# A change to a kernel

A Trainium2 kernel in raw Bass. Each change is traced through the code before it is run; then its result is given, and at the end why.

## The inputs

The reference program's inputs, by name, type and shape:

~~~text
x: float32 [16, 64, 64, 96]
L0_conv_W1: float32 [384, 96]
L0_conv_b1: float32 [384]
L0_conv_W2: float32 [96, 384]
L0_conv_b2: float32 [96]
L0_conv_coef: float32 [384, 3]
L1_conv_W_in: float32 [384, 96]
L1_conv_conv_w: float32 [192, 3]
L1_conv_conv_b: float32 [192]
L1_conv_W_x: float32 [38, 192]
L1_conv_W_dt: float32 [192, 6]
L1_conv_b_dt: float32 [192]
L1_conv_A_log: float32 [192, 16]
L1_conv_D: float32 [192]
L1_conv_W_out: float32 [96, 192]
~~~

## The kernel

This version passes the check below. Parts that the changes do not touch are left out, as marked.

~~~python
from contextlib import ExitStack
import numpy as np
import concourse.bass as bass
from concourse import mybir
F32 = mybir.dt.float32
BF16 = mybir.dt.bfloat16
ALU = mybir.AluOpType
ACT = mybir.ActivationFunctionType
NS, HH, WW, C = 16, 64, 64, 96
L = HH * WW
GROUP = 3
HID = 384
NF = HID // 128
GW, GH = 100, 98
NB = GW // 4
BC = 4 * GH
DI, DSTATE, RANK = 192, 16, 6
T = 512
NC8 = L // T
NJ, NQ = DI // 32, DSTATE // 4
NU = NJ * NQ
NG = NU // 3
NHC, NAV, NHS = 6, 8, 6
XB_H = 8
LEAD = 2
RING = 3
BATCH = 8
OUT_AT = 20
AT = {
    "pe": dict(pb=1, red=5),
    "act": dict(xn=8, y=(18, 6), d=13, mid=23, batch=16),
    "dve": dict(),
    "pool": dict(u=23, bc=(17, 20), y=(18, 9)),
    "sp": dict(rd=(1, 2, 3, 4), ru=(7, 9, 11, 13), cs=(15, 16, 17, 18), dl=20, du=3, x1=19, out=23),
}
LAG = {"pe": 0, "act": 4, "dve": 2, "pool": 1, "sp": 1}
UNRINGED = ("SLD", "WLD", "DLD", "WARM")
BATCHED = ("X", "Z", "DBC", "DT")
def s_steps():
    out = []
    for b in range(HH // XB_H):
        out += [("ST", b), ("SA", b), ("SB", b)]
    return out
def w_steps():
    out = []
    for b in range(NB + 3):
        if b < NB:
            out.append(("W_up", b))
        if 1 <= b <= NB:
            out += [("W_f", b - 1, f) for f in range(NF)]
        if b >= 3 and (b % 2 == 0 or b == NB + 2):
            out.append(("W_dn", (b - 3) // 2))
        if 2 <= b <= NB + 1:
            out.append(("W_2", b - 2))
    return out
def d_steps():
    return [(h, k) for k in range(NC8) for h in ("D_lo", "D_hi")]
W_HEAD = 72
S_LAST, W_FIRST, W_LAST, D_FIRST, D_LAST = 86, 106, 91, 101, 136
X_AT, Z_AT, DBC_AT, DT_AT = (10, 7), (11, 11), 15, 18
KEEP_FREE = tuple(range(9, 11))
PE_US = {"ST": 0.45, "SA": 0.70, "SB": 0.70, "W_up": 0.70, "W_f": 0.71, "W_2": 2.10, "W_dn": 0.75, "D_lo": 1.20, "D_hi": 1.20,
         "X": 2.72, "Z": 0.92, "DBC": 1.82, "DT": 0.50, "OUT": 2.70, "WARM": 0.215}
PE_PB, PE_RED = 0.22, 1.00
WARM_TO = 4.8
OFFSET = {"S": 2, "D": 1}
def even(steps, lo, hi):
    free = [p for p in range(lo, hi + 1) if p % NU not in KEEP_FREE]
    return [(free[i * len(free) // len(steps)], st) for i, st in enumerate(steps)]
def loads(lo, hi, rows):
    load = {}
    for p in range(lo, hi + 1):
        load[p] = PE_PB * (p % 3 == AT["pe"]["pb"]) + PE_RED * ((p - AT["pe"]["red"]) % 3 == 0)
    for p, st in rows:
        if lo <= p <= hi:
            load[p] += PE_US.get(st[0], 0.2)
    return load
def level(steps, lo, hi, rows):
    load = loads(lo, hi, rows)
    groups = {}
    for p in range(lo, hi + 1):
        groups.setdefault((p - 1) // 3, []).append(p)
    for limit in range(300, 1200, 5):
        out, todo = [], list(steps)
        for slots in groups.values():
            room = limit / 100 * len(slots) / 3 - sum(load[p] for p in slots)
            share = room / len(slots)
            for i, p in enumerate(slots):
                while (todo and p % NU not in KEEP_FREE and room >= PE_US[todo[0][0]] / 2
                       and room > share * (len(slots) - 1 - i)):
                    room -= PE_US[todo[0][0]]
                    out.append((p, todo.pop(0)))
        if not todo:
            return out
    raise ValueError("the steps find no place")
def warm(rows):
    load = loads(0, NC8 * NU - 1, rows)
    out = []
    for p in range(3, NC8 * NU, 3):
        short = WARM_TO - load[p] - load[p - 1] - load[p - 2]
        out += [(p, ("WARM", p, i)) for i in range(int(short / PE_US["WARM"]))]
    return out
def mamba_rows(k, z_only=False):
    at = k * NU
    rows = [(at + Z_AT[t], ("Z", k, t)) for t in range(2)]
    if not z_only:
        rows += [(at + X_AT[t], ("X", k, t)) for t in range(2)] + [(at + DBC_AT, ("DBC", k))]
        rows += [(at + DT_AT, ("DT", k, t)) for t in range(2)]
    return rows
def stage_rows(s, w_head, w_tail, d, beside=()):
    rows, w = [], w_steps()
    if s:
        rows += [(0, ("SLD", 0))] + even(s_steps(), 3, S_LAST) + [(S_LAST + 5, ("SG1", 0)), (S_LAST + 10, ("SG2", 0))]
    if d:
        rows += [(D_FIRST - 6, ("DLD", 0)), (D_FIRST - 2, ("DG", 0))] + even(d_steps(), D_FIRST, D_LAST)
        rows += [(D_LAST + 5, ("DG1", 0)), (D_LAST + 10, ("DG2", 0))]
    if w_tail:
        rows += level(w[W_HEAD:], 0, W_LAST, rows + list(beside))
    if w_head:
        rows += [(S_LAST + 4, ("WLD", 0)), (W_FIRST - 3, ("WG", 0))] + even(w[:2], W_FIRST - 8, W_FIRST - 6)
        rows += level(w[2:W_HEAD], W_FIRST, NC8 * NU - 1, rows + list(beside))
    return rows
def padded(rows):
    rows = sorted(rows, key=lambda r: r[0])
    n = sum(st[0] not in UNRINGED for _, st in rows)
    return rows + [(rows[-1][0], ("PAD", i)) for i in range(-n % RING)]
def plan_of(kind):
    rows = []
    for k in range(NC8):
        if kind != "last" or k < NC8 - LEAD:
            rows += mamba_rows(k)
        elif k == NC8 - LEAD:
            rows += mamba_rows(k, True)
        rows.append((k * NU + OUT_AT, ("PAD", -1) if kind == "first" and k == 0 else ("OUT", k)))
    if kind == "last":
        rows.append((NC8 * NU + OUT_AT, ("OUT", NC8)))
        return padded(rows)
    rows = stage_rows(kind != "tail", kind != "tail", True, True, rows) + rows
    return padded(rows + (warm(rows) if kind != "tail" else []))
def plan_before():
    rows = [r for r in stage_rows(False, True, False, False) if r[0] > 140]
    for k in (NC8 - 2, NC8 - 1):
        rows += [r for r in mamba_rows(k) if not (k == NC8 - 2 and r[1][0] == "Z")]
    return padded(rows)
def head_before():
    return [st for p, st in stage_rows(True, True, False, False) if 90 <= p <= 140]
def alone(*streams):
    rows = []
    for steps in streams:
        rows += [(i / len(steps), st) for i, st in enumerate(steps)]
    return padded(rows)
def build(nc, A):
    ctx = ExitStack()
    with ctx:
        def sb(name, shape, dt=F32):
            return ctx.enter_context(nc.sbuf_tensor(name, shape, dt))
        def ps(name, shape):
            return ctx.enter_context(nc.psum_tensor(name, shape, F32))
        def sem(name):
            return ctx.enter_context(nc.semaphore(name))
        t1_d = nc.dram_tensor("t1_scratch", [NS, GW, HH * C], F32, kind="Internal").ap()
        v2_d = nc.dram_tensor("v2_scratch", [NS, HH, GW, C], F32, kind="Internal").ap()
        xt_d = nc.dram_tensor("xt_scratch", [NS, C, L], F32, kind="Internal").ap()
        x1_d = nc.dram_tensor("x1_scratch", [NS, C, L], F32, kind="Internal").ap()
        dl_d = nc.dram_tensor("delta_scratch", [2, DI, T], F32, kind="Internal").ap()
        du_d = nc.dram_tensor("deltax_scratch", [2, DI, T], F32, kind="Internal").ap()
        dc_d = nc.dram_tensor("c_scratch", [2, DSTATE, T], F32, kind="Internal").ap()
# ... lines 168 to 170 left out
        dn_w = sb("dn_w", [GW, 96])
# ... lines 172 to 192 left out
        xb = sb("xb", [128, 2, 4, C])
# ... lines 194 to 199 left out
        rr = sb("rr", [GW, 2, 4, C])
# ... lines 201 to 214 left out
        gnd = sb("gnd", [C, 2])
# ... lines 216 to 246 left out
        py = ps("py", [128, 512])
        ld_w = sem("ld_w")
        sp_passed = sem("sp_passed")
        zset = sem("zset")
        setup_v = sem("setup_v")
        setup_a = sem("setup_a")
        pe_conv = sem("pe_conv")
        cb_free = [sem(f"cb_free{i}") for i in range(RING)]
        xb_ld = [sem("xb_ld0"), sem("xb_ld1")]
        t1_st = sem("t1_st")
        t1_ld = [sem("t1_ld0"), sem("t1_ld1")]
        v2_st = [sem("v2_st0"), sem("v2_st1")]
        rr_ld = [sem("rr_ld0"), sem("rr_ld1")]
        xs_bn = sem("xs_bn")
        x1_bn = sem("x1_bn")
        dve_m = [sem("dve_ms"), sem("dve_md")]
        act_dd = sem("act_dd")
        act_v = [sem("act_vs"), sem("act_vd")]
        xt_st = sem("xt_st")
        xt_ld = [sem("xt_ld0"), sem("xt_ld1")]
        x1_st = [sem("x1_st0"), sem("x1_st1")]
        act_w = sem("act_w")
        pool_w = sem("pool_w")
        pool_s = sem("pool_s")
        pool_d = sem("pool_d")
# ... lines 272 to 290 left out
        pool_hc = sem("pool_hc")
        pe_red = sem("pe_red")
        act_y = sem("act_y")
        act_d = sem("act_d")
        pool_y = sem("pool_y")
        pool_g = sem("pool_g")
        out_st = sem("out_st")
        xtok = A["x"].rearrange("s h w c -> s (h w) c")
        otok = A["out"].rearrange("s h w c -> s (h w) c")
        def tok(ap, s, t0_, n):
            v = ap[bass.ds(s, 1), t0_:t0_ + n, :].rearrange("o t c -> (o t) c")
            return v.rearrange("(i p) c -> p i c", p=128)
        loads = [
            (up_w[:, :, :], A["up_w"]), (up_h[:, :], A["up_h"]), (dn_h[:, :], A["dn_h"]),
            (dn_w[:, :], A["dn_w"]), (ident[:, :], A["ident"]), (gavg[:, :], A["gavg"]),
            (w1t[:, :], A["W1T"]), (w2t[:, :, :], A["W2T"].rearrange("(f p) c -> p f c", p=128)),
            (g2[:, 0, :, 0:C], A["W1"].rearrange("(f p) c -> p f c", p=128)),
            (b1t[:, :], A["b1"]),
            (coef[:, :, :], A["coef"].rearrange("(f p) k -> p f k", p=128)),
# ... lines 310 to 319 left out
            (wdt[32:32 + RANK, :], A["WdtT"]), (wdt[96:96 + RANK, :], A["WdtT"]),
            (wx[:, :, 0:RANK + 2 * DSTATE], A["WxT"].rearrange("(t p) e -> p t e", p=C)),
            (wx[:, :, 96:96 + RANK], A["WxT"][:, 2 * DSTATE:2 * DSTATE + RANK].rearrange("(t p) e -> p t e", p=C)),
        ]
        N_FREE = len(loads) - 2
        HEAD = w_steps()[:W_HEAD] + [("WLD", 0), ("WG", 0)]
        SETUP_STEPS = 3
        N_SETUP = 12
        BEFORE = [alone([("SLD", 0)] + s_steps() + [("SG1", 0), ("SG2", 0)]),
                  alone([("WLD", 0), ("WG", 0)] + w_steps(), [("SLD", 0)] + s_steps()),
                  alone([("DLD", 0), ("DG", 0)] + d_steps() + [("DG1", 0), ("DG2", 0)], head_before()), plan_before()]
        FIRST, FULL, TAIL, LAST = [plan_of(kind) for kind in ("first", "full", "tail", "last")]
        LOOPS = NS - 2
        def ringed(plan):
            return sum(st[0] not in UNRINGED for _, st in plan)
        UF = ringed(FULL)
        starts = [SETUP_STEPS]
        for plan in BEFORE:
            starts.append(starts[-1] + ringed(plan))
        base_full = starts[-1]
        base_tail = base_full + LOOPS * UF
        assert ringed(FIRST) == UF and UF % RING == 0 and all(v % RING == 0 for v in starts)
        class Steps:
            def __init__(self, plan, base, thirds, s, prev=None, whole_w=False):
                self.plan, self.base, self.thirds, self.s, self.prev = plan, base, thirds, s, prev
                self.whole_w = whole_w
                self.at = {st: i for i, st in enumerate(st for _, st in plan if st[0] not in UNRINGED)}
            def find(self, st, user):
                if st in self.at and (st not in HEAD or user in HEAD or self.whole_w):
                    return self.at[st]
                before = {p: i for i, p in enumerate(p for _, p in self.prev if p[0] not in UNRINGED)}
                return before[st] - len(before)
            def sample(self, st):
                if st[0][0] == "W":
                    return self.s + (2 if st in HEAD and not self.whole_w else 1)
                return self.s + OFFSET[st[0][0]]
            def done(self, i):
                return count(pe_conv, self.base + i + 1)
            def freed(self, i):
                return count(cb_free[i % RING], self.thirds + (i // RING + 1))
            def freed_all(self, steps):
                last = [max([i for i in steps if i % RING == p], default=None) for p in range(RING)]
                return [(cb_free[p], self.freed(i)) for p, i in enumerate(last) if i is not None]
        def run(when, unit_fn, step_fn, a_fn, c_fn):
            def iteration(st, chunks, units, last=False):
                todo = list(st.plan)
                for k in chunks:
# ... lines 367 to 374 left out
                for _, step in todo:
                    step_fn(st, step)
            for plan, base, s, whole_w in zip(BEFORE[:3], starts, (-2, -1, -1), (False, True, False)):
                st = Steps(plan, base, base // RING, s, None, whole_w)
                for _, step in plan:
                    step_fn(st, step)
            iteration(Steps(BEFORE[3], starts[3], starts[3] // RING, -1, BEFORE[2]), (NC8 - 2, NC8 - 1), False)
            iteration(Steps(FIRST, base_full, base_full // RING, 0, BEFORE[3]), range(NC8), True)
            for s in range(1, LOOPS):
# ... lines 384 to 388 left out
        def count(sm, v):
            return max(v, 0)
        def ahead(s, k):
            return (s, k + LEAD) if k + LEAD < NC8 else (s + 1, k + LEAD - NC8)
        block = ctx.enter_context(nc.Block())
        @block.sync
        def _(sp):
            for dst, src in loads[:N_FREE]:
                sp.dma_start(dst, src).then_inc(ld_w, 16)
            sp.wait_ge(zset, count(zset, 3))
            sp.sem_inc(sp_passed, 1)
            for dst, src in loads[N_FREE:]:
                sp.dma_start(dst, src).then_inc(ld_w, 16)
            def load_xb(x, b):
                sp.dma_start(xb[:, b % 2], tok(xtok, x, b * T, T)).then_inc(xb_ld[b % 2], 16)
            def load_t1(w, m):
                src = t1_d[bass.ds(w, 1)].rearrange("o w f -> (o w f)").rearrange(
                    "(i p c) -> p i c", p=128, c=C)[:, 5 * m:5 * m + 5, :]
                sp.dma_start(t1r[:, m % 2], src).then_inc(t1_ld[m % 2], 16)
            def load_rr(d, m):
                src = v2_d[bass.ds(d, 1), 4 * m:4 * m + 4].rearrange("o h w c -> (o h) w c").rearrange(
                    "h w c -> w h c")
                sp.dma_start(rr[:, m % 2], src).then_inc(rr_ld[m % 2], 16)
            def load_xt(d, k):
                src = xt_d[bass.ds(d, 1), :, k * T:(k + 1) * T].rearrange("o c t -> (o c) t")
                sp.dma_start(xt[:, k % 2], src).then_inc(xt_ld[k % 2], 16)
            def step(st, key):
                name, b = key[:2]
                if name in BATCHED or name in ("OUT", "PAD", "WARM"):
                    return
                x = st.sample(key)
                i = st.at.get(key)
                if name == "SLD":
                    load_xb(x, 0)
                    load_xb(x, 1)
                if name == "WLD":
                    sp.wait_ge(t1_st, count(t1_st, (x + 1) * 128))
                    sp.sem_inc(sp_passed, 1)
                    load_t1(x, 0)
                    load_t1(x, 1)
                if name == "DLD":
                    sp.wait_ge(v2_st[0], count(v2_st[0], (x + 1) * (16 * 7)))
                    sp.sem_inc(sp_passed, 1)
                    sp.wait_ge(v2_st[1], count(v2_st[1], (x + 1) * (16 * 6)))
                    sp.sem_inc(sp_passed, 1)
                    sp.wait_ge(xt_st, count(xt_st, (x + 1) * 128))
                    sp.sem_inc(sp_passed, 1)
                    for m in range(2):
                        load_rr(x, m)
                        load_xt(x, m)
                if name == "SB":
                    for bank_free, n_free in st.freed_all([i, st.find(("SA", b), key)]):
                        sp.wait_ge(bank_free, n_free)
                        sp.sem_inc(sp_passed, 1)
                    dst = t1_d[bass.ds(x, 1), :, b * XB_H * C:(b + 1) * XB_H * C].rearrange(
                        "o w f -> (o w) f")
                    sp.dma_start(dst, t1s[:, :, :].rearrange("p h c -> p (h c)"))\
                        .then_inc(t1_st, 16)
                    if b + 2 < HH // XB_H:
# ... lines 448 to 460 left out
                    dst = v2_d[x, :, 8 * b:8 * b + rows // 16, :].rearrange("h (e w) c -> e h (w c)", w=4)
                    sp.dma_start(dst, v2s[0:rows, b % 2]).then_inc(v2_st[b % 2], 16)
                if name == "ST":
                    sp.wait_ge(cb_free[i % RING], st.freed(i))
                    sp.sem_inc(sp_passed, 1)
                    dst = xt_d[bass.ds(x, 1), :, b * T:(b + 1) * T].rearrange("o c t -> (o c) t")
                    sp.dma_start(dst, xs[:, :]).then_inc(xt_st, 16)
                if name in ("D_lo", "D_hi"):
                    m = 2 * b + (name == "D_hi")
                    if m + 2 < 2 * NC8:
                        sp.wait_ge(pe_conv, st.done(i))
                        sp.sem_inc(sp_passed, 1)
                        load_rr(x, m + 2)
                if name == "D_hi" and b + 2 < NC8:
                    load_xt(x, b + 2)
                if name == "D_hi":
                    for bank_free, n_free in st.freed_all([i, st.find(("D_lo", b), key)]):
                        sp.wait_ge(bank_free, n_free)
                        sp.sem_inc(sp_passed, 1)
                    dst = x1_d[bass.ds(x, 1), :, b * T:(b + 1) * T].rearrange("o c t -> (o c) t")
                    sp.dma_start(dst, x1s[:, b % 2]).then_inc(x1_st[b % 2], 16)
            def load_x1c(s, k):
                for p in range(2):
                    sp.wait_ge(x1_st[p], count(x1_st[p], (s + 1) * 64))
                    sp.sem_inc(sp_passed, 1)
                sp.wait_ge(act_xn, count(act_xn, (s * NC8 + k) * 2))
                sp.sem_inc(sp_passed, 1)
                src = x1_d[bass.ds(s, 1), :, k * T:(k + 1) * T].rearrange("o c t -> (o c) t")
                sp.dma_start(x1c[:, :], src).then_inc(x1c_ld, 16)
            def load_x1o(s, k):
                src = x1_d[bass.ds(s, 1), :, k * T:(k + 1) * T].rearrange("o c t -> (o c) t")
                sp.dma_start(x1o[:, :], src).then_inc(x1o_ld, 16)
            def a_part(st, k, n):
                s2, k2 = ahead(st.s, k)
# ... lines 495 to 509 left out
            def c_part(st, k, n):
                G = st.s * NC8 + k
                at = AT["sp"]
                if not ((G < -1 or G + 1 >= NS * NC8)):
                    p = (k + 1) % 2
                    if n == at["du"]:
# ... lines 516 to 533 left out
                    for r in range(4):
# ... lines 535 to 541 left out
                        if n == at["cs"][r]:
                            src = dc_d[p].rearrange("(q r) f -> r q f", r=4)[r].partition_broadcast(32)
                            sp.dma_start(cs[rows, p], src).then_inc(cs_ld[p], 16)
                if n == at["out"] and not (G < 1):
                    i = st.at[("OUT", k)]
# ... lines 547 to 562 left out
        def _(pe):
            pe.wait_ge(ld_w, count(ld_w, 16 * len(loads)))
            pe.wait_ge(setup_v, count(setup_v, 5))
            for f in range(NF):
                mm = pe.matmul(cb[0:C, 0, 0:C], g2[:, 0, f, 0:C], g2[:, 1, f, 0:C], start=(f == 0), stop=(f == NF - 1))
            mm.then_inc(pe_conv, 1)
            for f in range(NF):
                mm = pe.matmul(cb[0:C, 1, 0:1], w2t[:, f, :], fcst[:, f:f + 1], start=(f == 0), stop=(f == NF - 1))
            mm.then_inc(pe_conv, 1)
            pe.transpose(cb[0:C, 2, 0:C], ident[0:C, 0:C], ident[0:C, 0:C]).then_inc(pe_conv, 1)
            pe.wait_ge(setup_v, count(setup_v, N_SETUP))
            pe.wait_ge(setup_a, count(setup_a, 2))
            def step(st, key):
# ... lines 576 to 592 left out
                if name in BATCHED:
                    batched(st, key, bank).then_inc(pe_conv, 1)
                    return
                if name == "OUT":
                    out(st, b, bank).then_inc(pe_conv, 1)
                    return
                x = st.sample(key)
                if name == "ST":
                    pe.wait_ge(xb_ld[b % 2], count(xb_ld[b % 2], x * 64 + (b // 2 + 1) * 16))
                    for j in range(4):
                        mm = pe.transpose(bank[0:C, 128 * j:128 * j + 128], xb[:, b % 2, j, :], ident[:, :])
                elif name in ("SA", "SB"):
                    r = int(name == "SB")
                    half = slice(64 * r, 64 * r + 64)
                    mm = pe.matmul(bank[0:GW, 0:4 * C], up_w[half, r, :],
                                   xb[half, b % 2].rearrange("p i c -> p (i c)"), start=True, stop=True)
                elif name in ("SG1", "DG1"):
                    v = int(name == "DG1")
                    pe.wait_ge(dve_m[v], count(dve_m[v], x + 1))
                    mm = pe.matmul(bank[0:C, 0:1], gavg[:, :], mv[:, v, 0:1], start=True, stop=True)
                elif name in ("SG2", "DG2"):
                    v = int(name == "DG2")
                    pe.wait_ge(act_v[v], count(act_v[v], x + 1))
                    mm = pe.matmul(bank[0:C, 0:1], gavg[:, :], vv[:, v:v + 1], start=True, stop=True)
                elif name == "WG":
                    pe.wait_ge(pool_s, count(pool_s, x * 2 + 2))
                    for f in range(NF):
                        mm = pe.matmul(bank[:, f:f + 1], w1t[:, 128 * f:128 * f + 128], gnx[:, 1:2],
                                       start=True, stop=True)
                elif name == "W_up":
                    for e in range(2):
                        i2 = 2 * b + e
                        m = i2 // 5
                        if i2 % 5 == 0 or e == 0:
                            pe.wait_ge(t1_ld[m % 2], count(t1_ld[m % 2], x * 80 + (m // 2 + 1) * 16))
                        mm = pe.matmul(bank[0:C, e * 2 * GH:(e + 1) * 2 * GH], t1r[:, m % 2, i2 % 5, :],
                                       up_h[:, :], start=True, stop=True)
                elif name == "W_f":
                    f = key[2]
                    if f == 0:
                        pe.wait_ge(act_w, count(act_w, x * 2 + 2))
                    mm = pe.matmul(bank[:, 0:BC], w1a[:, 128 * f:128 * f + 128], xu[:, b % 2, :],
                                   start=True, stop=True)
                elif name == "W_2":
                    for j in range(4):
                        for f in range(NF):
                            mm = pe.matmul(bank[0:GH, C * j:C * j + C], g2[:, b % 2, f, GH * j:GH * j + GH],
                                           w2c[:, f, :], start=(f == 0), stop=(f == NF - 1))
                elif name == "W_dn":
                    for e in range(2 * b, min(2 * b + 2, NB)):
                        half = slice(HH * (e % 2), HH * (e % 2) + HH)
                        mm = pe.matmul(bank[half, 0:4 * C], dn_h[:, :], vr[:, e % 2, :], start=True, stop=True)
                elif name == "DG":
                    pe.wait_ge(pool_w, count(pool_w, x * 2 + 2))
                    mm = pe.matmul(bank[0:C, 0:1], wlin[:, :], gnd[:, 1:2], start=True, stop=True)
                elif name in ("D_lo", "D_hi"):
                    hf = int(name == "D_hi")
                    m = 2 * b + hf
                    if hf == 0:
                        pe.wait_ge(xt_ld[b % 2], count(xt_ld[b % 2], x * 64 + (b // 2 + 1) * 16))
                    pe.wait_ge(rr_ld[m % 2], count(rr_ld[m % 2], x * 128 + (m // 2 + 1) * 16))
                    o = bank[0:C, 0:4 * 96].rearrange("c (h w) -> c h w", h=4)
                    pe.matmul(o[:, :, 0:WW], wtot[:, :],
                              xt[:, b % 2, hf * 256:hf * 256 + 256].rearrange("c (h w) -> c h w", h=4),
                              start=True, stop=False, skip_group_check=True)
                    for j in range(4):
                        mm = pe.matmul(o[:, j, :], rr[:, m % 2, j, :], dn_w[:, :], start=False, stop=(j == 3),
                                       skip_group_check=True)
                mm.then_inc(pe_conv, 1)
            def batched(st, key, bank):
                name, k = key[:2]
                s2, k2 = ahead(st.s, k)
                G2 = s2 * NC8 + k2
                if name == "X":
                    t = key[2]
                    pe.wait_ge(act_xn, count(act_xn, G2 * 2 + 2))
                    for tap in range(3):
                        mm = pe.matmul(bank[0:C, :], wtap[:, tap, t, :], xn[:, k2 % 2, tap:tap + T],
                                       start=(tap == 0), stop=(tap == 2))
                    return mm
                if name == "Z":
                    t = key[2]
                    return pe.matmul(bank[0:C, :], winz[:, C * t:C * t + C], xn[:, (k + 1) % 2, 2:T + 2],
                                     start=True, stop=True)
                if name == "DBC":
                    for t in range(2):
                        mm = pe.matmul(bank[:, :], wx[:, t, :], xcs[:, k2 % 4, t, :], start=(t == 0), stop=(t == 1))
                    return mm
                t = key[2]
                rows = slice(32 + 64 * t, 32 + 64 * t + RANK)
                return pe.matmul(bank[0:C, :], wdt[rows, C * t:C * t + C], dbc[rows, :], start=True, stop=True)
            def out(st, k, bank):
                G = st.s * NC8 + k
                p = (k - 1) % 4
                pe.wait_ge(pool_g, count(pool_g, G * 2))
                pe.wait_ge(x1o_ld, count(x1o_ld, G * 16))
                for b in range(4):
                    tb = slice(128 * b, 128 * b + 128)
                    o = bank[:, C * b:C * b + C]
                    for t in range(2):
                        pe.matmul(o, xcs[:, p, t, tb], wo[:, t, :], start=(t == 0), stop=False)
                    mm = pe.matmul(o, x1o[:, tb], ident[0:C, 0:C], start=False, stop=True)
                return mm
            def spread_b(G, k, g):
                if g == 0:
                    pe.wait_ge(pool_bc, count(pool_bc, G * 2 + 2))
                pe.wait_ge(dve_bu, count(dve_bu, G * NG + g))
                pe.matmul(pb[:, :], selb[:, g % NQ, :], bc3[:, k % 4, :], start=True, stop=True).then_inc(pe_b, 1)
            def reduce(s, k, g):
                G = s * NC8 + k
                hf, q = g // NQ, g % NQ
                pe.wait_ge(pool_hc, count(pool_hc, G * NU + 3 * g + 3))
                if q == 0:
                    pe.wait_ge(act_y, count(act_y, G * 2 + hf))
                for j in range(3):
                    mm = pe.matmul(py[32 * j:32 * j + 32, :], rsel[:, :], hc[:, (3 * g + j) % NHC, :],
                                   start=(q == 0), stop=(q == NQ - 1), skip_group_check=True)
                mm.then_inc(pe_red, 1)
            def unit(s, k, n):
                G = s * NC8 + k
                if G == 0 and n == 0:
                    spread_b(G, k, 0)
                if n % 3 == AT["pe"]["pb"]:
                    if n // 3 + 1 < NG:
                        spread_b(G, k, n // 3 + 1)
                    elif not (G + 1 == NS * NC8):
                        spread_b(G + 1, k + 1, 0)
                if n % 3 == AT["pe"]["red"] % 3 and n >= AT["pe"]["red"]:
                    reduce(s, k, (n - AT["pe"]["red"]) // 3)
            def c_part(st, k, n):
                G = st.s * NC8 + k
                late = n + NU - AT["pe"]["red"]
                if late < NU and late % 3 == 0 and not (G < 1):
                    reduce(st.s + (k - 1) // NC8, (k - 1) % NC8, late // 3)
            run(lambda row: row[0], unit, step, lambda st, k, n: None, c_part)
        @block.scalar
        def _(act):
            act.wait_ge(ld_w, count(ld_w, 16 * len(loads)))
            act.activation(nega[:, :, :], nega[:, :, :], ACT.Exp).then_inc(setup_a, 1)
            act.activation(selb[:, :, :].rearrange("p q m -> p (q m)"), sels, ACT.Copy).then_inc(setup_a, 1)
            act.wait_ge(setup_v, count(setup_v, N_SETUP))
            n_dd = [0]
            def step(st, key):
                if key[0] in UNRINGED or key[0] in ("PAD", "DG"):
                    return
                name, b = key[:2]
                i = st.at[key]
                bank = cb[:, i % RING]
                fr = cb_free[i % RING]
                if name in BATCHED:
                    batched(st, key, i)
                    return
                if name == "OUT":
                    G = st.s * NC8 + b
# ... lines 747 to 750 left out
                x = st.sample(key)
                if name in ("SG1", "DG1"):
                    v = int(name == "DG1")
                    act.wait_ge(dve_m[v], count(dve_m[v], x + 1))
                    act.wait_ge(pe_conv, st.done(i))
                    act.activation(mg[:, v:v + 1], bank[0:C, 0:1], ACT.Copy, scale=-1.0).then_inc(fr, 1)
                    act.wait_ge(fr, st.freed(i))
                    n_dd[0] += 1
                    act.activation(dd[:, v:v + 1], mg[:, v:v + 1], ACT.Square, bias=mv[:, v, 0:1]).then_inc(act_dd, 1)
                    act.wait_ge(act_dd, count(act_dd, n_dd[0]))
                    act.activation(vv[:, v:v + 1], dd[:, v:v + 1], ACT.Identity, bias=mv[:, v, 1:2]).then_inc(act_v[v], 1)
                    return
                if name in ("SG2", "DG2"):
                    v = int(name == "DG2")
                    act.wait_ge(pe_conv, st.done(i))
                    act.activation(ve[:, v:v + 1], bank[0:C, 0:1], ACT.Identity, bias=eps[:, :]).then_inc(fr, 1)
                    return
                if name == "WG":
                    act.wait_ge(pool_s, count(pool_s, x * 2 + 2))
                    act.wait_ge(pe_conv, st.done(i))
                    act.wait_ge(pool_w, count(pool_w, x * 2))
                    act.activation(w1a[:, :], w1t[:, :], ACT.Copy, scale=gnx[:, 0:1]).then_inc(act_w, 1)
                    act.activation(gnd[:, :], gnx[:, :], ACT.Copy).then_inc(act_w, 1)
                    return
                out = None
                if name in ("SA", "SB"):
# ... lines 777 to 779 left out
                    out = t1s[:, :, :].rearrange("p (i r) c -> p i r c", r=2)[:, :, par, :]
                    src = bank[0:GW, 0:4 * C].rearrange("p (i c) -> p i c", i=4)
                elif name == "W_up":
                    out, src = xu[:, b % 2, :], bank[0:C, 0:BC]
                elif name == "W_2":
                    out, src = vr[:, b % 2, :], bank[0:GH, 0:4 * C]
                elif name == "W_dn":
                    act.wait_ge(v2_st[b % 2], count(v2_st[b % 2], x * (16 * (7 - b % 2)) + (b // 2) * 16))
                    rows = HH * min(2, NB - 2 * b)
                    out, src = v2s[0:rows, b % 2, :], bank[0:rows, 0:4 * C]
                elif name == "ST":
                    act.wait_ge(xt_st, count(xt_st, x * 128 + b * 16))
                    act.wait_ge(xs_bn, count(xs_bn, x * 8 + b))
                    out, src = xs[:, :], bank[0:C, :]
                if out is not None:
                    act.wait_ge(pe_conv, st.done(i))
                    act.activation(out, src, ACT.Copy).then_inc(fr, 1)
                elif name == "W_f":
                    f = key[2]
                    act.wait_ge(pe_conv, st.done(i))
                    if b == 0 and f == 0:
                        w = st.find(("WG", 0), key)
                        act.wait_ge(cb_free[w % RING], st.freed(w))
                    act.activation(g2[:, b % 2, f, :], bank[:, 0:BC], ACT.Square, bias=b1a[:, f:f + 1]).then_inc(fr, 1)
                elif name in ("D_lo", "D_hi"):
                    hf = int(name == "D_hi")
                    act.wait_ge(pe_conv, st.done(i))
                    if b == 0:
                        g = st.find(("DG", 0), key)
                        act.wait_ge(cb_free[g % RING], st.freed(g))
                    act.wait_ge(x1_st[b % 2], count(x1_st[b % 2], x * 64 + (b // 2) * 16))
                    act.wait_ge(x1_bn, count(x1_bn, x * 8 + b - 1))
                    act.activation(x1s[:, b % 2, 256 * hf:256 * hf + 256].rearrange("c (h w) -> c h w", h=4),
                                   bank[0:C, 0:384].rearrange("c (h w) -> c h w", h=4)[:, :, 0:WW],
                                   ACT.Identity, bias=cst[:, 0:1]).then_inc(fr, 1)
            def batched(st, key, i):
                name, k = key[:2]
                s2, k2 = ahead(st.s, k)
                G2 = s2 * NC8 + k2
                bank = cb[0:C, i % RING, :]
                full = cb[:, i % RING, :]
                fr = cb_free[i % RING]
                if name == "X":
                    t = key[2]
                    act.wait_ge(pe_conv, st.done(i))
                    act.activation(xcs[:, k2 % 4, t, :], bank, ACT.Silu, bias=tapb[:, t:t + 1]).then_inc(fr, 1)
                elif name == "Z":
                    t = key[2]
                    act.wait_ge(pool_g, count(pool_g, (G2 - LEAD) * 2))
                    act.wait_ge(pe_conv, st.done(i))
                    act.activation(zs[:, (k + 1) % 2, t, :], bank, ACT.Silu).then_inc(fr, 1)
                elif name == "DBC":
                    act.wait_ge(dc_st, count(dc_st, G2 * 16))
                    act.wait_ge(pe_conv, st.done(i))
                    act.wait_ge(pool_bc, count(pool_bc, G2 * 2))
                    act.activation(bc3[0:DSTATE, k2 % 4, :], full[0:DSTATE, :], ACT.Copy).then_inc(act_hi, 1)
                    act.activation(dbc[:, :], full, ACT.Copy).then_inc(fr, 1)
                else:
                    t = key[2]
                    act.wait_ge(du_st, count(du_st, G2 * 16))
                    act.wait_ge(pe_conv, st.done(i))
                    act.activation(dlt[:, t, :], bank, ACT.Softplus, bias=bdt[:, t:t + 1]).then_inc(fr, 1)
            def unit(s, k, n):
                G = s * NC8 + k
                j = 3 * (n // 12) + n % 3
                q = n // 3 % NQ
                if n == 0:
                    act.wait_ge(rd_ld[k % 2], count(rd_ld[k % 2], s * (4 * 64) + (k // 2 + 1) * 64))
                act.wait_ge(dve_h, count(dve_h, G * NU + n + 1 - NAV))
                act.activation(av[:, n % NAV, :], rep_d[:, k % 2, j, :], ACT.Exp, scale=nega[:, q, j:j + 1])\
                    .then_inc(act_a, 1)
            def a_part(st, k, n):
# ... lines 852 to 863 left out
                act.wait_ge(act_xn, count(act_xn, G2 * 2))
                act.activation(xn[:, k2 % 2, 0:2], zero2[:, :] if k2 == 0 else xn[:, (k2 - 1) % 2, T:T + 2], ACT.Copy)\
                    .then_inc(act_xn, 1)
                act.wait_ge(x1c_ld, count(x1c_ld, (G2 + 1) * 16))
                act.activation(xn[:, k2 % 2, 2:T + 2], x1c[:, :], ACT.Identity,
                               bias=gna[:, 1:2], scale=gna[:, 0:1]).then_inc(act_xn, 1)
            def when(row):
                if row[1][0] in ("X", "Z"):
                    return row[1][1] * NU + AT["act"]["batch"]
                return row[0] + LAG["act"]
            def c_part(st, k, n):
                if n == AT["act"]["d"] and 0 <= st.s * NC8 + k + 1 < NS * NC8:
                    for hf in range(2):
                        xc = xcs[:, (k + 1) % 4, hf, :]
                        act.wait_ge(pool_u, count(pool_u, st.s * NC8 + k + 2))
                        act.activation(xc, xc, ACT.Copy, scale=dskip[:, hf:hf + 1]).then_inc(act_d, 1)
                G = st.s * NC8 + k - (AT["act"]["y"].index(n) if n in AT["act"]["y"] else 0)
                if n in AT["act"]["y"] and not (G < 0) and not (n == AT["act"]["y"][0] and k == NC8):
                    hf = AT["act"]["y"].index(n)
                    act.wait_ge(pool_y, count(pool_y, G * 2 + hf))
                    act.wait_ge(pe_red, count(pe_red, G * NG + (hf + 1) * NQ))
                    act.activation(yv[:, :], py[0:C, :], ACT.Copy).then_inc(act_y, 1)
            run(when, unit, step, a_part, c_part)
        @block.vector
        def _(dve):
# ... lines 889 to 896 left out
            def setup(ins):
                n_set[0] += 1
                ins.then_inc(setup_v, 1)
                dve.wait_ge(setup_v, count(setup_v, n_set[0]))
# ... lines 901 to 909 left out
            dve.wait_ge(setup_a, count(setup_a, 2))
            setup(dve.tensor_scalar(nega[:, :, :], nega[:, :, :], -1.0, None, ALU.mult))
            dve.wait_ge(pe_conv, count(pe_conv, 3))
            dve.tensor_copy(wlin[:, :], cb[0:C, 0, 0:C]).then_inc(cb_free[0], 1)
            dve.tensor_tensor(cbase[:, :], cb[0:C, 1, 0:1], b2t[:, :], ALU.add).then_inc(cb_free[1], 1)
            dve.tensor_copy(spare[:, 2:3], cb[0:C, 2, 0:1]).then_inc(cb_free[2], 1)
            assert n_set[0] == N_SETUP
            def step(st, key):
                name, b = key[:2]
                if name in ("SLD", "WLD", "DLD", "WARM", "SG1", "SG2", "DG1", "DG2") or name in BATCHED or name == "OUT":
                    return
                i = st.at[key]
                bank = cb[:, i % RING]
                fr = cb_free[i % RING]
                if name == "PAD":
                    dve.wait_ge(pe_conv, st.done(i))
                    dve.tensor_copy(spare[:, i % RING:i % RING + 1], bank[0:C, 0:1]).then_inc(fr, 1)
                    return
                x = st.sample(key)
                if name == "ST":
                    dve.wait_ge(fr, st.freed(i))
                    dve.bn_stats(bst[:, 0, b, :], xs[:, :]).then_inc(xs_bn, 1)
                    if b == 7:
                        dve.wait_ge(xs_bn, count(xs_bn, x * 8 + 8))
                        dve.wait_ge(act_v[0], count(act_v[0], x))
                        dve.bn_aggr(mv[:, 0, :], bst[:, 0].rearrange("c a b -> c (a b)")).then_inc(dve_m[0], 1)
                elif name == "D_hi":
                    for bank_free, n_free in st.freed_all([i, st.find(("D_lo", b), key)]):
                        dve.wait_ge(bank_free, n_free)
                    dve.bn_stats(bst[:, 1, b, :], x1s[:, b % 2, :]).then_inc(x1_bn, 1)
                    if b == 7:
                        dve.wait_ge(x1_bn, count(x1_bn, x * 8 + 8))
                        dve.wait_ge(act_v[1], count(act_v[1], x))
                        dve.bn_aggr(mv[:, 1, :], bst[:, 1].rearrange("c a b -> c (a b)")).then_inc(dve_m[1], 1)
                elif name == "WG":
                    dve.wait_ge(pe_conv, st.done(i))
                    dve.tensor_tensor(b1a[:, :], bank[:, 0:NF], b1t[:, :], ALU.add).then_inc(fr, 1)
                elif name == "DG":
                    dve.wait_ge(pe_conv, st.done(i))
                    dve.tensor_tensor(cst[:, :], bank[0:C, 0:1], cbase[:, :], ALU.add).then_inc(fr, 1)
            def unit(s, k, n):
                G = s * NC8 + k
# ... lines 952 to 961 left out
                dve.wait_ge(act_a, count(act_a, G * NU + n + 1))
                start = state[:, g, n % 3:n % 3 + 1] if k > 0 else zero_state[:, 0:1]
                dve.tensor_tensor_scan(hs[:, n % NHS, :], av[:, n % NAV, :], b3[:, n % 3, :], start, ALU.mult, ALU.add)\
                    .then_inc(dve_h, 1)
            run(lambda row: row[0] + LAG["dve"], unit, step, lambda st, k, n: None, lambda st, k, n: None)
        @block.gpsimd
        def _(pool):
            pool.wait_ge(zset, count(zset, 3))
            def step(st, key):
                if key[0] == "DLD":
                    x = st.sample(key)
                    pool.wait_ge(act_w, count(act_w, x * 2 + 2))
                    pool.tensor_tensor(wtot[:, :], wlin[:, :], gnd[:, 0:1].broadcast_to([C, C]), ALU.mult).then_inc(pool_w, 1)
                    pool.wait_ge(pool_w, count(pool_w, x * 2 + 1))
                    pool.tensor_tensor(wtot[:, :], wtot[:, :], ident[0:C, 0:C], ALU.add).then_inc(pool_w, 1)
                if key[0] in ("SG2", "DG2"):
                    v = int(key[0] == "DG2")
                    x = st.sample(key)
                    i = st.at[key]
                    pool.wait_ge(cb_free[i % RING], st.freed(i))
                    if v:
                        pool.wait_ge(act_gn, count(act_gn, x))
                    else:
                        pool.wait_ge(act_w, count(act_w, x * 2))
                    gn = gn1 if v else gnx
                    made = pool_d if v else pool_s
                    pool.tensor_tensor(gn[:, 0:1], ve[:, v:v + 1], mhalf[:, :], ALU.pow).then_inc(made, 1)
                    pool.wait_ge(made, count(made, x * 2 + 1))
                    pool.tensor_tensor(gn[:, 1:2], mg[:, v:v + 1], gn[:, 0:1], ALU.mult).then_inc(made, 1)
            def unit(s, k, n):
                G = s * NC8 + k
                g = n // 3
                if n == 0:
                    pool.wait_ge(cs_ld[k % 2], count(cs_ld[k % 2], s * (4 * 64) + (k // 2 + 1) * 64))
                if n % 3 == 0:
                    pool.wait_ge(pe_red, count(pe_red, G * NG + g + 1 - NHC // 3))
                pool.wait_ge(dve_h, count(dve_h, G * NU + n + 1))
                pool.tensor_tensor(hc[:, n % NHC, :], hs[:, n % NHS, :], cs[:, k % 2, g % NQ, :], ALU.mult)\
                    .then_inc(pool_hc, 1)
                if n % 3 == 2:
                    pool.tensor_copy(state[:, g, :], hs[:, n % NHS - 2:n % NHS + 1, T - 1]).then_inc(pool_st, 1)
            def a_part(st, k, n):
                if n in AT["pool"]["bc"]:
                    s2, k2 = ahead(st.s, k)
                    G2 = s2 * NC8 + k2
                    if st.s >= 0:
# ... lines 1008 to 1010 left out
                        if n == AT["pool"]["y"][0]:
                            pool.wait_ge(pool_g, count(pool_g, (G2 - LEAD) * 2 + 1))
                    else:
                        pool.wait_ge(pool_s, count(pool_s, 4))
                        pool.wait_ge(pool_u, count(pool_u, G2))
# ... lines 1016 to 1030 left out
            def c_part(st, k, n):
# ... lines 1032 to 1034 left out
                G = st.s * NC8 + k - hf
# ... lines 1036 to 1046 left out
    def up(n):
        j, w = np.arange(n)[:, None], np.arange(64)[None, :]
        a = np.exp(2j * np.pi * k * (j / n - w / 64)[..., None]).sum(-1).real
        return (a + 2 * np.cos(2 * np.pi * 32 * j / n) * (-1.0) ** w) / 64
    def down(n):
        i, j = np.arange(64)[:, None], np.arange(n)[None, :]
        a = np.exp(2j * np.pi * k * (i / 64 - j / n)[..., None]).sum(-1).real
        return (a + np.cos(2 * np.pi * 32 * j / n) * (-1.0) ** i) / n
# ... lines 1055 to 1059 left out
    dn_w = np.zeros((GW, 96), np.float32)
    dn_w[:, 0:64] = down(GW).T
    return up_w, up_h, down(GH).T.astype(np.float32), dn_w
def selectors():
    sel = np.zeros((96, 2 * NQ, 128), np.float32)
    for q in range(2 * NQ):
        for m in range(128):
            for part in range(3):
                sel[32 * part + 4 * q + m // 32, q, m] = 1
    rsel = np.tile(np.eye(32, dtype=np.float32), (4, 1))
    return sel.reshape(96, -1), rsel
def kernel(**inputs):
# ... lines 1072 to 1074 left out
    up_w, up_h, dn_h, dn_w = resampling()
# ... lines 1076 to 1092 left out
    aps = {k[3:]: nc.dram_tensor(k, a.shape, mybir.dt.from_np(a.dtype), kind="ExternalInput").ap()
           for k, a in arrays.items()}
    aps["out"] = nc.dram_tensor("out", (NS, HH, WW, C), F32, kind="ExternalOutput").ap()
# ... lines 1096 to 1099 left out
~~~

## The check

Each version is built for the chip and then run in the instruction-level simulator with its race detector on. The run must end, and the outputs must be finite and agree with the reference within bounds. A version can fail by a data race, a semaphore race, a deadlock, NaN or inf, wrong values, a read of memory that it has not written, or a refusal by the build. The simulator fills memory that was never written with NaN and refuses most reads of bytes that still belong to an earlier tile.

## Change 1, to the kernel above

~~~diff
--- before.py
+++ after.py
@@ -34,7 +34,7 @@
     "sp": dict(rd=(1, 2, 3, 4), ru=(7, 9, 11, 13), cs=(15, 16, 17, 18), dl=20, du=3, x1=19, out=23),
 }
 LAG = {"pe": 0, "act": 4, "dve": 2, "pool": 1, "sp": 1}
-UNRINGED = ("SLD", "WLD", "DLD", "WARM")
+UNRINGED = ("SLD", "WLD", "DLD", "DW", "WARM")
 BATCHED = ("X", "Z", "DBC", "DT")
 def s_steps():
     out = []
@@ -63,6 +63,7 @@
          "X": 2.72, "Z": 0.92, "DBC": 1.82, "DT": 0.50, "OUT": 2.70, "WARM": 0.215}
 PE_PB, PE_RED = 0.22, 1.00
 WARM_TO = 4.8
+DW_AT = 60
 OFFSET = {"S": 2, "D": 1}
 def even(steps, lo, hi):
     free = [p for p in range(lo, hi + 1) if p % NU not in KEEP_FREE]
@@ -112,7 +113,7 @@
     if s:
         rows += [(0, ("SLD", 0))] + even(s_steps(), 3, S_LAST) + [(S_LAST + 5, ("SG1", 0)), (S_LAST + 10, ("SG2", 0))]
     if d:
-        rows += [(D_FIRST - 6, ("DLD", 0)), (D_FIRST - 2, ("DG", 0))] + even(d_steps(), D_FIRST, D_LAST)
+        rows += [(DW_AT, ("DW", 0)), (D_FIRST - 6, ("DLD", 0)), (D_FIRST - 2, ("DG", 0))] + even(d_steps(), D_FIRST, D_LAST)
         rows += [(D_LAST + 5, ("DG1", 0)), (D_LAST + 10, ("DG2", 0))]
     if w_tail:
         rows += level(w[W_HEAD:], 0, W_LAST, rows + list(beside))
@@ -256,7 +257,7 @@
         t1_st = sem("t1_st")
         t1_ld = [sem("t1_ld0"), sem("t1_ld1")]
         v2_st = [sem("v2_st0"), sem("v2_st1")]
-        rr_ld = [sem("rr_ld0"), sem("rr_ld1")]
+        rr_ld = [sem(f"rr_ld{p}") for p in range(4)]
         xs_bn = sem("xs_bn")
         x1_bn = sem("x1_bn")
         dve_m = [sem("dve_ms"), sem("dve_md")]
@@ -297,6 +298,8 @@
         out_st = sem("out_st")
         xtok = A["x"].rearrange("s h w c -> s (h w) c")
         otok = A["out"].rearrange("s h w c -> s (h w) c")
+        def rows_of(m):
+            return rr[:, m % 4] if m % 4 < 2 else xb[0:GW, m % 4 - 2]
         def tok(ap, s, t0_, n):
             v = ap[bass.ds(s, 1), t0_:t0_ + n, :].rearrange("o t c -> (o t) c")
             return v.rearrange("(i p) c -> p i c", p=128)
@@ -327,7 +330,7 @@
         N_SETUP = 12
         BEFORE = [alone([("SLD", 0)] + s_steps() + [("SG1", 0), ("SG2", 0)]),
                   alone([("WLD", 0), ("WG", 0)] + w_steps(), [("SLD", 0)] + s_steps()),
-                  alone([("DLD", 0), ("DG", 0)] + d_steps() + [("DG1", 0), ("DG2", 0)], head_before()), plan_before()]
+                  alone([("DW", 0), ("DLD", 0), ("DG", 0)] + d_steps() + [("DG1", 0), ("DG2", 0)], head_before()), plan_before()]
         FIRST, FULL, TAIL, LAST = [plan_of(kind) for kind in ("first", "full", "tail", "last")]
         LOOPS = NS - 2
         def ringed(plan):
@@ -408,7 +411,7 @@
             def load_rr(d, m):
                 src = v2_d[bass.ds(d, 1), 4 * m:4 * m + 4].rearrange("o h w c -> (o h) w c").rearrange(
                     "h w c -> w h c")
-                sp.dma_start(rr[:, m % 2], src).then_inc(rr_ld[m % 2], 16)
+                sp.dma_start(rows_of(m), src).then_inc(rr_ld[m % 4], 16)
             def load_xt(d, k):
                 src = xt_d[bass.ds(d, 1), :, k * T:(k + 1) * T].rearrange("o c t -> (o c) t")
                 sp.dma_start(xt[:, k % 2], src).then_inc(xt_ld[k % 2], 16)
@@ -433,9 +436,10 @@
                     sp.sem_inc(sp_passed, 1)
                     sp.wait_ge(xt_st, count(xt_st, (x + 1) * 128))
                     sp.sem_inc(sp_passed, 1)
-                    for m in range(2):
+                    for m in range(4):
                         load_rr(x, m)
-                        load_xt(x, m)
+                        if m < 2:
+                            load_xt(x, m)
                 if name == "SB":
                     for bank_free, n_free in st.freed_all([i, st.find(("SA", b), key)]):
                         sp.wait_ge(bank_free, n_free)
@@ -467,10 +471,10 @@
                     sp.dma_start(dst, xs[:, :]).then_inc(xt_st, 16)
                 if name in ("D_lo", "D_hi"):
                     m = 2 * b + (name == "D_hi")
-                    if m + 2 < 2 * NC8:
+                    if m + 4 < 2 * NC8:
                         sp.wait_ge(pe_conv, st.done(i))
                         sp.sem_inc(sp_passed, 1)
-                        load_rr(x, m + 2)
+                        load_rr(x, m + 4)
                 if name == "D_hi" and b + 2 < NC8:
                     load_xt(x, b + 2)
                 if name == "D_hi":
@@ -643,20 +647,22 @@
                         half = slice(HH * (e % 2), HH * (e % 2) + HH)
                         mm = pe.matmul(bank[half, 0:4 * C], dn_h[:, :], vr[:, e % 2, :], start=True, stop=True)
                 elif name == "DG":
-                    pe.wait_ge(pool_w, count(pool_w, x * 2 + 2))
+                    pe.wait_ge(act_w, count(act_w, x * 2 + 2))
                     mm = pe.matmul(bank[0:C, 0:1], wlin[:, :], gnd[:, 1:2], start=True, stop=True)
                 elif name in ("D_lo", "D_hi"):
                     hf = int(name == "D_hi")
                     m = 2 * b + hf
+                    if m == 0:
+                        pe.wait_ge(pool_w, count(pool_w, x * 2 + 2))
                     if hf == 0:
                         pe.wait_ge(xt_ld[b % 2], count(xt_ld[b % 2], x * 64 + (b // 2 + 1) * 16))
-                    pe.wait_ge(rr_ld[m % 2], count(rr_ld[m % 2], x * 128 + (m // 2 + 1) * 16))
+                    pe.wait_ge(rr_ld[m % 4], count(rr_ld[m % 4], x * 64 + (m // 4 + 1) * 16))
                     o = bank[0:C, 0:4 * 96].rearrange("c (h w) -> c h w", h=4)
                     pe.matmul(o[:, :, 0:WW], wtot[:, :],
                               xt[:, b % 2, hf * 256:hf * 256 + 256].rearrange("c (h w) -> c h w", h=4),
                               start=True, stop=False, skip_group_check=True)
                     for j in range(4):
-                        mm = pe.matmul(o[:, j, :], rr[:, m % 2, j, :], dn_w[:, :], start=False, stop=(j == 3),
+                        mm = pe.matmul(o[:, j, :], rows_of(m)[:, j, :], dn_w[:, :], start=False, stop=(j == 3),
                                        skip_group_check=True)
                 mm.then_inc(pe_conv, 1)
             def batched(st, key, bank):
@@ -916,7 +922,7 @@
             assert n_set[0] == N_SETUP
             def step(st, key):
                 name, b = key[:2]
-                if name in ("SLD", "WLD", "DLD", "WARM", "SG1", "SG2", "DG1", "DG2") or name in BATCHED or name == "OUT":
+                if name in ("SLD", "WLD", "DLD", "DW", "WARM", "SG1", "SG2", "DG1", "DG2") or name in BATCHED or name == "OUT":
                     return
                 i = st.at[key]
                 bank = cb[:, i % RING]
@@ -968,7 +974,7 @@
         def _(pool):
             pool.wait_ge(zset, count(zset, 3))
             def step(st, key):
-                if key[0] == "DLD":
+                if key[0] == "DW":
                     x = st.sample(key)
                     pool.wait_ge(act_w, count(act_w, x * 2 + 2))
                     pool.tensor_tensor(wtot[:, :], wlin[:, :], gnd[:, 0:1].broadcast_to([C, C]), ALU.mult).then_inc(pool_w, 1)
~~~

### Trace

1. The diff, hunk by hunk.
   - `UNRINGED` gains "DW", so DW takes no `cb` bank.
   - `DW_AT = 60`; `stage_rows` adds `("DW", 0)` at row 60.
   - `rr_ld` grows from two semaphores to four. `rows_of(m)` gives `rr[:, m % 4]` or `xb[0:GW, m % 4 - 2]`.
   - `BEFORE[2]` puts DW in front of DLD and DG, making the D stream one longer.
   - `load_rr` uses `rows_of(m)` and `rr_ld[m % 4]`. DLD preloads four row blocks and two xt blocks, and D steps prefetch m + 4.
   - PE: DG waits on `act_w` instead of `pool_w`. D_lo 0 takes the `pool_w` wait. D steps use the new slots and counts.
   - DVE skips DW. Pool builds `wtot` at DW instead of DLD.

2. Counts of `rr_ld`. There are 16 blocks (m = 0..15) per sample over four slots, so four loads and 64 per slot. For x = 0: m = 0 waits 16, m = 7 waits 32 on slot 3, m = 15 waits 64 on slot 3. For x = 1, m = 0 waits 80. Each slot's next load (m + 4) is issued after `pe_conv` reaches `st.done(i)` of step m, the last reader. One load per slot is in flight within a sample, so the counts agree.

3. Shapes. `xb` is [128, 2, 4, C] and `rr` is [GW, 2, 4, C]. `xb[0:100, p]` has shape [100, 4, C], F32, starting at partition 0, as `dn_w` does. The matmul `rows_of(m)[:, j, :]` contracts 100 partitions with both operands in SBUF. Legal.

4. Does the D load into `xb` overwrite S data that PE still reads? S steps end by row 86 and DLD is at 95. In SB 7 the SP waits `st.freed_all([SB, SA])`; ACT frees those banks only after `pe_conv`, so PE has finished SA 7 and SB 7. ST 7 is covered by its own freed wait. DLD follows on SP. Closed there.

5. Does the next SLD overwrite `xb` while m = 14 or 15 is read? The D steps with m ≥ 12 have no prefetch wait, but D_hi 7 on SP waits for the banks of D_lo 7 and D_hi 7 to be freed, after PE's reads. D_hi 5 and 6 do the same for their pairs. The next SLD comes later on SP. In the prologue, sample 1's S steps all lie in `BEFORE[1]`, ahead of DLD in `BEFORE[2]`. Closed.

6. `wtot` is now written at row 60. Could PE still be in the previous sample's D steps? Pool's DG2 step of the previous sample waits for DG2's bank to be freed. PE issues DG2 after D_hi 7, and matmuls complete in program order. Pool reaches DW afterwards, so the overwrite is ordered. D_lo 0 waits `pool_w` x*2+2 before the first read of the new `wtot`.

7. `gnd` is written by ACT in WG of the next sample and read by Pool in DW and by PE in DG. ACT's WG waits `pool_w` ≥ x*2, which protects Pool's read. PE's read is protected only by plan order: ACT waits `pe_conv` for WG, so DG must stand before WG on PE. In the steady plan DG is at 99 and WG at 103, so it does. The prologue uses `alone`, where order comes from i / len, and must be worked out.

8. Positions in `BEFORE[2]`. The D stream was DLD, DG, 16 D steps, DG1, DG2: 20 entries, DG at 1/20 = 0.050. It now has 21 entries with DG third: 2/21 = 0.0952.
   `head_before()` is unsorted, in the order of `stage_rows(True, True, False, False)` limited to rows 90..140: SG1, SG2, WLD, WG, W_up 0, W_up 1, then the levelled steps. WG has index 3, so its position is 3/N. WG precedes DG exactly when N > 31.5, meaning at least 26 levelled steps in rows 106..140.

9. The size of N. `level` places 70 steps in rows 106..191, 29 groups. Each full group loses 0.22 + 1.00 to base load. Try a room of 2.40 per group. The groups take: f f f; up f f; f W_2; up f f; f W_2; up f f; f dn; W_2; up f f; f W_2; up f f. That is 3+3+2+3+2+3+2+1+3+2+3 = 27 steps in 11 groups, through row 138, with rows 139 and 140 adding more.
   This room yields 11 steps per five groups, about 63 in 29 groups, so it cannot place 70. The accepted limit must be larger, and rows up to 140 then hold about 28 or more. The blocked rows 129 and 130 leave other slots of their groups usable. N is therefore about 34, and comfortably at least 32. WG sits near 3/34 = 0.088.

10. Resulting order in `BEFORE[2]`: DW (0), SG1 (0), SG2 (0.029), DLD (0.048), WLD (0.059), WG (0.088), DG (0.095), W_up 0 (0.118), D_lo 0 (0.143). WG now stands before DG; at 0.050 DG had stood before WLD.

11. Which samples? With s = -1 and `whole_w` False, WG belongs to HEAD, so x = s + 2 = 1. DG has x = s + 1 = 0. DG must read sample 0's `gnd`, but WG writes sample 1's.

12. Does anything order the two? ACT, WG: `pool_s` ≥ 4, `pe_conv` at `st.done(WG)`, `pool_w` ≥ 2, then `act.activation(gnd[:, :], gnx[:, :], ACT.Copy)`. The `pool_w` value 2 comes from DW of sample 0, which needs only `act_w` ≥ 2, so no deadlock. PE, DG: `act_w` ≥ 0*2+2 = 2, met in `BEFORE[1]`, then a matmul reading `gnd[:, 1:2]`.
    ACT's `pe_conv` wait covers WG, one ring step before DG. The ring order is SG1 (bank 0), SG2 (bank 1), WG (bank 2), DG (bank 0). Reuse of bank 0 requires SG1 freed, which says nothing about WG's `gnd` write. Part of PE's step is left out, but a bank-reuse wait there gives no such edge, and ACT has no later PE wait before writing. The read and write of `gnd` are unordered.

13. Other effects. If ACT wins, DG computes `cst` from sample 1's shift and sample 0 is wrong. The race exists on either timing. `w1a` is also rewritten at WG, but the `W_f` steps of sample 0 are all in `BEFORE[1]` and PE passed them first.

14. Weighing: the new buffers, counts and `wtot` are ordered. The extra DW entry moves DG behind the next sample's WG in the third prologue plan, leaving PE's read of `gnd` against ACT's overwrite with no semaphore between. The detector should report this before outputs are compared; wrong values are the secondary possibility. Forecast: a data race on `gnd`.

Verdict before the run: it fails with a data race (chance of passing: 6 in 100).

### Result

The version failed with a data race.

~~~text
RaceCondition: Single-core race (core 0)
WRITE(gnd) without proper synchronization with prior op READ(gnd) which is PE instruction #567, but this WRITE is only synchronized with PE instructions through #566.
Prior Instruction I-11355 :  PE Matmult wait:S[act_w]>=2 out=[dt.float32@cb_set:[[1536, 96], [1, 1]]] in=[dt.float32@gnd_set+1:[[2, 96], [1, 1]], dt.float32@wlin_set:[[96, 96], [1, 96]]] start_tensor_calc=True stop_tensor_calc=True tile_size=(128, 128) tile_position=(0, 0)  update:S[pe_conv]++1
Current Instruction I-38659 : ACT Activation out=[dt.float32@gnd_set:[[2, 96], [1, 2]]] in=[dt.float32@gnx_set:[[2, 96], [1, 2]], 0, 1, 0] func=ActivationFunctionType.Copy  update:S[act_w]++1
~~~

## Trying a fix

Steps 8 to 12 found this fault. PE #567 is sample 0's DG, reading `gnd`; ACT I-38659 is sample 1's WG write, ordered only through #566. The repair restores DG's place 1/20, ahead of WG, so that WG's existing `pe_conv` wait covers the read.

~~~diff
--- before.py
+++ after.py
@@ -331,5 +331,5 @@
         BEFORE = [alone([("SLD", 0)] + s_steps() + [("SG1", 0), ("SG2", 0)]),
                   alone([("WLD", 0), ("WG", 0)] + w_steps(), [("SLD", 0)] + s_steps()),
-                  alone([("DW", 0), ("DLD", 0), ("DG", 0)] + d_steps() + [("DG1", 0), ("DG2", 0)], head_before()), plan_before()]
+                  alone([("DW", 0)], [("DLD", 0), ("DG", 0)] + d_steps() + [("DG1", 0), ("DG2", 0)], head_before()), plan_before()]
         FIRST, FULL, TAIL, LAST = [plan_of(kind) for kind in ("first", "full", "tail", "last")]
         LOOPS = NS - 2
~~~

DW becomes a stream of its own at position 0, and the stable sort keeps it first. DG returns to 0.05, ahead of WG near 0.088, so the wait on WG's matmul also covers DG's read. DW is unringed, so no bank count moves, and its `act_w` count is already met. The main risk is a second race hidden by this stop, above all on the shared `xb` slots, whose printed waits appear complete. A pass is likely. Chance of passing: 88 in 100.

The patched version passed the check.

The passing run confirms the reordered prologue. The patch cures the fault: DG again precedes WG, which already waits `pe_conv`. It was not run on a chip. Nothing of the change is given up. An added `pe_conv` wait for DG in ACT's WG step of `BEFORE[2]` would be another place to mend. The forecast's "WG near 0.088" is low on N: by `level`'s rules N is about 39, so WG stands near 0.077.

## Why change 1 failed

The rule that decides the case comes from the code: `alone` places an entry at i / len, and ACT's write of `gnd` in WG is ordered only behind the PE steps up to WG itself. Before the change DG, at 1/20, was one of those. Moving DG's wait from `pool_w` to `act_w` is not the missing edge, since either wait guards only the producer side.

A chip would be exposed too: the Trainium skill (its architecture page) says the engines run in parallel and synchronize only through semaphores, and that unsynced access to the same memory is a real hazard. Whether the timing bites is not run.

The trace in hindsight. The forecast was right and by the real cause. Steps 8 and 10 to 12 decided it.

Step 9's grouping at a room of 2.40, 27 steps in 11 groups, follows `level`'s rules; no OUT, X, Z or DBC rows enter, since `beside` is empty. Its estimate of N as "about 34" is low. The first limit that lets a group take up f f f or W_2 up is 3.70, a room of 2.48, and the rows through 140 then hold about 33 levelled steps, so N is nearer 39 and WG stands near 3/39 = 0.077, not 0.088. Step 10's positions for SG2, WLD, WG and W_up 0 rest on the same N and are too high; with N = 39 they are 0.026, 0.051, 0.077 and 0.103, and its order stands. The bound it needed, N of at least 32, holds either way, and the message confirms what it was for: WG before DG.

The run of the patched version contradicted none of the trace's other closings.

To carry over. When a step is inserted into a plan that places entries by index over length, recompute the merged order and check every buffer whose protection is only that its reader stands before the overwriting step whose completion the writer waits for.
